# A change to a kernel

A Trainium2 kernel in raw Bass. Each change is traced through the code before it is run; then its result is given, and at the end why.

## The inputs

From the reference program:

~~~python
kernel_name = 'mk_prb_d1_jaxref_r8_51bd08'
~~~

The reference program's inputs, by name, type and shape:

~~~text
L0_attn_x: float32 [16, 256, 128]
L0_attn_W_q: float32 [128, 128]
L0_attn_W_k: float32 [128, 128]
L0_attn_W_v: float32 [128, 128]
L0_attn_W_o: float32 [128, 128]
L0_attn_gn_weight: float32 [128]
L0_attn_gn_bias: float32 [128]
L0_ffn_norm_w: float32 [128]
L0_ffn_w_macro: float32 [4, 128]
L0_ffn_w_micro: float32 [4, 2, 128]
L0_ffn_w1: float32 [8, 256, 128]
L0_ffn_w2: float32 [8, 128, 256]
~~~

## The kernel

This version passes the check below. Parts that the changes do not touch are left out, as marked.

~~~python
from contextlib import ExitStack
import concourse.bass as bass
from concourse import mybir
F32 = mybir.dt.float32
F32R = mybir.dt.float32r
ALU = mybir.AluOpType
ACT = mybir.ActivationFunctionType
AX_X = mybir.AxisListType.X
P = 128
B, T, D = 16, 256, 128
H = 16
DH = D // H
GH = 4
G = H // GH
TB = T // P
ITEM = 512
TI = ITEM // P
NI = B * T // ITEM
SLOTS = 2 * NI
E = 8
NG, PG = 4, 2
F = 256
FC = F // P
K = E * FC
LAG = 3
SCORE_AT = 5
RING = 4
NR = NG + E
LN_EPS = 1e-5
RMS_EPS = 1e-6
TOPK_EPS = 1e-9
LNBUF = 4
CONST = {}
_at = 0
for _name, _w in (("ident", P), ("earlier", NG * NG), ("wins_needed", NG), ("minus_half", 8),
                  ("over_d", 4), ("rms_eps", 4), ("kdecay_tok", P), ("qdecay", P), ("headmask", P), ("headmean", P),
                  ("blockmask", GH), ("decay", H * P)):
    CONST[_name] = (_at, _at + _w)
    _at += _w
NCONST = _at
NFIRST = CONST["kdecay_tok"][0]
NSECOND = CONST["decay"][0]
WPROJ = 1 + K // 4
WGROUPS = 2 + 2 * K // 4
LN_OPS = TI + 6
DOWN_AT = (1, 4, 6, 8)
COMBINE_AT = 3
CBC_PARTS = 4
ROUTER_OPS = 24
ROUTER_PARTS = 15
ROUTER_AT = 7
V_COPIES = 3
GN_OPS = 13
COPIES = 3
ROWS = 32 * COPIES
def constants():
    import numpy as np
    c = np.zeros((P, NCONST), np.float32)
    def put(name, a):
        lo, hi = CONST[name]
        c[:, lo:hi] = np.asarray(a, np.float64).reshape(a.shape[0], -1)
    head = np.arange(P) // DH
    gamma = 1.0 - 2.0 ** (-5.0 - np.arange(H))
    g = gamma[head][:, None]
    put("ident", np.eye(P))
    same = (head[:, None] == head[None, :]).astype(float)
    put("headmask", same)
    put("headmean", same / DH)
    put("kdecay_tok", (g ** -np.arange(P)[None, :]).T)
    put("qdecay", g ** np.arange(P, T)[None, :] / np.sqrt(DH))
    ahead = np.arange(P)[None, :] - np.arange(P)[:, None]
    put("decay", np.where(ahead[:, None, :] >= 0,
                          gamma[None, :, None] ** np.maximum(ahead, 0)[:, None, :], 0.0) / np.sqrt(DH))
    put("blockmask", (head[:, None] % GH == np.arange(GH)[None, :]).astype(float))
    put("earlier", np.tile((np.arange(NG)[:, None] > np.arange(NG)[None, :]).astype(float)[None], (P, 1, 1)))
    put("wins_needed", np.tile(np.arange(NG)[None] - 1.0, (P, 1)))
    put("over_d", np.full((P, 4), 1.0 / D))
    put("rms_eps", np.full((P, 4), RMS_EPS))
    put("minus_half", np.full((P, 8), -0.5))
    return c
def at(i, per_slot, nth):
    return i * per_slot + nth
def down_groups(k):
    return sum(a <= k for a in DOWN_AT)
def block_of(n):
    return (n - 1 if n < WPROJ else n - WPROJ - 1) * 4
def wait(eng, sem, value):
    if isinstance(value, int) and value <= 0:
        return
    eng.wait_ge(sem, value)
def program(nc, x, w_q, w_k, w_v, w_o, gn_weight, gn_bias, norm_w, w_macro, w_micro, w1, w2, const, out):
    z_dram = nc.dram_tensor("z_rounds", (2 * NI * ITEM, D), F32, kind="Internal").ap()
    xa_dram = nc.dram_tensor("x_plus_attn", (B * T, D), F32, kind="Internal").ap()
    c_dram = nc.dram_tensor("combine", (SLOTS * E * TI, P), F32, kind="Internal").ap()
    x_rows = x.rearrange("b t d -> (b t) d")
    out_rows = out.rearrange("b t d -> (b t) d")
    def item_rows(rows, i):
        return rows[bass.ds(i * ITEM, ITEM), :].rearrange("(t p) d -> p t d", p=P)
    def batch_rows(rows, b):
        return rows[bass.ds(b * T, T), :].rearrange("(t p) d -> p t d", p=P)
    with ExitStack() as ctx:
        def sb(name, shape, dt=F32):
            return ctx.enter_context(nc.sbuf_tensor(name, shape, dt))
        def bank(name):
            return ctx.enter_context(nc.psum_tensor(name, [P, 512], F32))
        def sem(name):
            return ctx.enter_context(nc.semaphore(name))
        cst = sb("cst", [P, NCONST])
        def const_of(name):
            return cst[:, CONST[name][0]:CONST[name][1]]
        ident = const_of("ident")
        vecs = sb("vecs", [P, 3])
        norm_col, gnw_col, gnb_col = (vecs[:, n:n + 1] for n in range(3))
        wnat = sb("wnat", [P, 4, D])
        rnat = sb("rnat", [NR, D])
        spare = sb("spare", [P, 2])
        wpr_hi = sb("wpr_hi", [P, 3, D], F32R)
        wpr_lo = sb("wpr_lo", [P, 3, D], F32R)
        wo = sb("wo", [P, D])
        router_w = sb("router_w", [P, 2 * NR], F32R)
        w1hi = sb("w1hi", [P, K, P], F32R)
        w1lo = sb("w1lo", [P, K, P], F32R)
        w2hi = sb("w2hi", [P, K, P], F32R)
        w2lo = sb("w2lo", [P, K, P], F32R)
        xln = sb("xln", [P, LNBUF, TI, D])
        w1nat = sb("w1nat", [P, K, D])
        w2nat_sb = sb("w2nat", [P, E, F])
        w2nat = w2nat_sb[:]
        def w2nat_block(c):
            return w2nat_sb[:, c // FC, (c % FC) * P:(c % FC + 1) * P]
        stats = sb("stats", [P, TI, 6])
        ln = sb("ln", [P, 6, TI])
        zt = sb("zt", [P, TI, D])
        zn = sb("zn", [P, TI, D])
        ms = sb("ms", [P, 3, TI])
        rstd = sb("rstd", [P, TI])
        zhi = sb("zhi", [P, 2, ITEM], F32R)
        zlo = sb("zlo", [P, 2, ITEM], F32R)
        logit = sb("logit", [P, TI, NR])
        rt = sb("rt", [P, 24, TI * NG])
        beats = sb("beats", [P, 3, TI, NG, NG])
        combine = sb("combine_tok", [P, NG, PG, TI])
        combine_T = sb("combine_T", [E * TI, P])
        cbc = sb("cbc", [P, 2, E, ITEM])
        hf = sb("hf", [P, RING, ITEM])
        hhi = sb("hhi", [P, RING, ITEM], F32R)
        hlo = sb("hlo", [P, RING, ITEM], F32R)
        prod = sb("prod", [P, 2, ITEM])
        acc = sb("acc", [P, 2, ITEM])
        base = sb("base", [P, TI, D])
        xa_in = sb("xa_in", [P, TI, D])
        res = sb("res", [P, TI, D])
        xt = sb("xt", [P, TB, D])
        xres = sb("xres", [P, TB, D])
        xhi = sb("xhi", [P, T], F32R)
        xlo = sb("xlo", [P, T], F32R)
        split = sb("split", [P, COPIES, 2 * T], F32R)
        stack = sb("stack", [ROWS, G, 2 * T], F32R)
        qblk = sb("qblk", [ROWS, G, GH, T], F32R)
        q1 = sb("q1", [P, P])
        vpad = sb("vpad", [P, TB, G, GH, GH, DH])
        v0 = sb("v0", [P, P])
        k0 = sb("k0", [P, P])
        state = sb("state", [P, P])
        A = [w1nat[:].rearrange("p (g h) q -> p g h q", g=G),
             w2nat_sb[:].rearrange("p e (a q) -> p (e a) q", q=P).rearrange("p (g h) q -> p g h q", g=G)]
        gst = sb("gst", [P, 6])
        gsq = sb("gsq", [P, 4])
        gmv = sb("gmv", [P, 2])
        ghm = sb("ghm", [P, 2])
        gv = sb("gv", [P, 7])
        ynT = wnat[:, 0:2, :].rearrange("p a n -> p (a n)")
        xa_out = wnat[:, 2:4, :]
        up = [bank(f"up{n}") for n in range(2)]
        down = [bank(f"down{n}") for n in range(2)]
        m0, m1, pp, yy = bank("m0"), bank("m1"), bank("pp"), bank("yy")
        wbank = [yy, down[0], down[1], m0, m1]
        s_const0 = sem("s_const0")
        s_const = sem("s_const")
        s_decay = sem("s_decay")
        s_vecs = sem("s_vecs")
        s_vecs2 = sem("s_vecs2")
        s_wnat = sem("s_wnat")
        s_rnat = sem("s_rnat")
        s_w1nat = sem("s_w1nat")
        s_w2nat = sem("s_w2nat")
        s_xln = sem("s_xln")
        s_zt = sem("s_zt")
        s_xt = sem("s_xt")
        s_xres = sem("s_xres")
        s_base = sem("s_base")
        s_xa_in = sem("s_xa_in")
        s_cbc = sem("s_cbc")
        s_cbc_first = [sem(f"s_cbc_first{n}") for n in range(CBC_PARTS)]
        s_z_stored = sem("s_z_stored")
        s_piece_stored = sem("s_piece_stored")
        s_xa_stored = sem("s_xa_stored")
        s_c_stored = sem("s_c_stored")
        s_wtp = sem("s_wtp")
        s_whi = sem("s_whi")
        s_wlo = sem("s_wlo")
        s_ln = sem("s_ln")
        s_ln_step = sem("s_ln_step")
        s_ln_var = sem("s_ln_var")
        s_ln_pow = sem("s_ln_pow")
        s_ln_centred = sem("s_ln_centred")
        s_sq = sem("s_sq")
        s_ms = sem("s_ms")
        s_rstd = sem("s_rstd")
        s_zn = sem("s_zn")
        s_zT = sem("s_zT")
        s_zhi = sem("s_zhi")
        s_zlo = sem("s_zlo")
        s_logit = sem("s_logit")
        s_logit_sb = sem("s_logit_sb")
        s_router = sem("s_router")
        s_tanh = sem("s_tanh")
        s_cT = sem("s_cT")
        s_cT_sb = sem("s_cT_sb")
        s_up = sem("s_up")
        s_hf = sem("s_hf")
        s_hhi = sem("s_hhi")
        s_hlo = sem("s_hlo")
        s_down = sem("s_down")
        s_prod = sem("s_prod")
        s_acc = sem("s_acc")
        s_fin = sem("s_fin")
        s_fin_sum = sem("s_fin_sum")
        s_fin_out = sem("s_fin_out")
        s_xT = sem("s_xT")
        s_xhi = sem("s_xhi")
        s_xlo = sem("s_xlo")
        s_proj = sem("s_proj")
        s_high = sem("s_high")
        s_low = sem("s_low")
        s_stack = [sem(f"s_stack{g}") for g in range(G)]
        s_qblk = sem("s_qblk")
        s_kvq = sem("s_kvq")
        s_v_sb = sem("s_v_sb")
        s_k0 = sem("s_k0")
        s_state = sem("s_state")
        s_state_sb = sem("s_state_sb")
        s_score = sem("s_score")
        s_A = sem("s_A")
        s_av = sem("s_av")
        s_gn = sem("s_gn")
        s_gn_ps = sem("s_gn_ps")
        s_gn_mean = sem("s_gn_mean")
        s_gn_stats = sem("s_gn_stats")
        s_yn = sem("s_yn")
        s_wo = sem("s_wo")
        s_wo_sb = sem("s_wo_sb")
        s_zero = sem("s_zero")
        s_zero_wide = sem("s_zero_wide")
        def bank_of(n):
            return wbank[n] if n < WPROJ else yy
        def z_of(j):
            return xln[:, j] if isinstance(j, int) and j < 2 else zt[:]
        def buf_of(c, par):
            return xln[:, c] if isinstance(c, int) else xln[:, 1 - par]
        def slots_of(eng, slot, pairs_alone=0):
            slot(0, 0, first=True)
            with eng.Fori(0, NI // 4) as it:
                slot(it * 2 + 1, 1, norm=True)
                slot(it * 2 + 2, 0, norm=True)
            with eng.Fori(NI // 4, NI // 2) as it:
                slot(it * 2 + 1, 1)
                slot(it * 2 + 2, 0)
            with eng.Fori(NI // 2, NI - 1 - pairs_alone) as it:
                slot(it * 2 + 1, 1, second=True)
                slot(it * 2 + 2, 0, second=True)
            for i in range(SLOTS - 1 - 2 * pairs_alone, SLOTS - 1):
                slot(i, i % 2, second=True)
            slot(SLOTS - 1, 1, second=True, last=True)
        block = ctx.enter_context(nc.Block())
        @block.sync
        def _(sp):
            def load_piece(c, par):
                sp.dma_start(buf_of(c, par), item_rows(x_rows, c)).then_inc(s_xln, 16)
            def store_piece(c, par):
                sp.wait_ge(s_ln, at(c, 1, 1))
                stored = s_z_stored if isinstance(c, int) and c == 0 else s_piece_stored
                sp.dma_start(item_rows(z_dram, c), buf_of(c, par)).then_inc(stored, 16)
            load_piece(0, 0)
            sp.dma_start(rnat[0:NG, :], w_macro).then_inc(s_rnat, 16)
            sp.dma_start(rnat[NG:NR, :], w_micro.rearrange("g e d -> (g e) d")).then_inc(s_rnat, 16)
            for n, w in enumerate((w_q, w_k, w_v, w_o)):
                sp.dma_start(wnat[:, n, :], w).then_inc(s_wnat, 16)
            sp.wait_ge(s_xln, 16)
            load_piece(1, 0)
            sp.dma_start(w2nat, w2.rearrange("e d f -> d e f")).then_inc(s_w2nat, 16)
            sp.dma_start(cst[:, NFIRST:NSECOND], const[:, NFIRST:NSECOND]).then_inc(s_const, 16)
            for c in (2, 3):
                sp.wait_ge(s_xln, at(c, 16, 0))
                load_piece(c, 0)
            sp.dma_start(vecs[:, 1:2], gn_weight.rearrange("(p o) -> p o", o=1)).then_inc(s_vecs2, 16)
            sp.dma_start(vecs[:, 2:3], gn_bias.rearrange("(p o) -> p o", o=1)).then_inc(s_vecs2, 16)
            sp.dma_start(cst[:, NSECOND:], const[:, NSECOND:]).then_inc(s_decay, 16)
            sp.dma_start(xres[:], batch_rows(x_rows, 0)).then_inc(s_xres, 16)
            store_piece(0, 0)
            def load_item(j):
                sp.wait_ge(s_zn, at(j, 1, 0))
                sp.dma_start(zt[:], item_rows(z_dram, j)).then_inc(s_zt, 16)
            def stack_group(b, g):
                wait(sp, s_score, at(b, TB * G, g + 1 - G))
                if g == 0:
                    sp.wait_ge(s_low, at(b, 1, 1))
                for c in range(COPIES):
                    sp.dma_start(stack[32 * c:32 * c + 32, g, :].bitcast(F32), split[32 * g:32 * g + 32, c, :].bitcast(F32))\
                        .then_inc(s_stack[g], 16)
            def combine_rows(j):
                return c_dram[bass.ds(j * (E * TI), E * TI), :]
            def spread_store(j):
                sp.wait_ge(s_cT_sb, at(j, 1, 1))
                sp.dma_start(combine_rows(j), combine_T[:]).then_inc(s_c_stored, 16)
            def spread_load(j, par, prods, signals):
                wait(sp, s_prod, prods)
                sp.wait_ge(s_c_stored, (j + 1) * 16)
                flat = combine_rows(j).rearrange("(o r) p -> o (r p)", o=1)
                dst = cbc[:, par].rearrange("p e t -> p (e t)")
                step = E * ITEM // len(signals)
                for n, signal in enumerate(signals):
                    cols = slice(n * step, (n + 1) * step)
                    sp.dma_start(dst[:, cols], flat[:, cols].broadcast_to([P, step])).then_inc(signal, 16)
            for g in range(G):
                stack_group(0, g)
            spread_store(0)
            spread_load(0, 0, 0, s_cbc_first)
            store_piece(1, 0)
            def finish_loads(i, second):
                sp.dma_start(base[:], item_rows(z_dram, i)).then_inc(s_base, 16)
                if isinstance(i, int) and i == SLOTS - 1:
                    sp.wait_ge(s_xa_stored, (B - 1) * 16)
                    sp.dma_start(xa_in[:, 0:TB, :], batch_rows(xa_dram, B - 2)).then_inc(s_xa_in, 16)
                elif second:
                    sp.wait_ge(s_xa_stored, (i - NI) * 32 + 32)
                    sp.dma_start(xa_in[:], item_rows(xa_dram, i - NI)).then_inc(s_xa_in, 16)
            def finish_store(i, second):
                if second:
                    sp.wait_ge(s_fin_out, at(i - NI, 1, 1))
                else:
                    sp.wait_ge(s_fin_sum, at(i, 1, 1))
                dst = item_rows(out_rows, i - NI) if second else item_rows(z_dram, i + NI)
                sp.dma_start(dst, res[:]).then_inc(s_z_stored, 16)
            def store_retention(b):
                sp.wait_ge(s_wo_sb, at(b, 1, 1))
                sp.dma_start(batch_rows(xa_dram, b), xa_out).then_inc(s_xa_stored, 16)
            def slot(i, par, first=False, norm=False, second=False, last=False):
                if norm:
                    c = i + 3
                    sp.wait_ge(s_piece_stored, at(c, 16, -32))
                    load_piece(c, par)
                if not first:
                    finish_loads(i - 1, second)
                if not last:
                    sp.wait_ge(s_xT, at(i, 1, 1))
                    if first:
                        sp.wait_ge(s_z_stored, 16)
                    sp.dma_start(xt[:], batch_rows(z_dram, i + 1)).then_inc(s_xt, 16)
                if not first:
                    store_retention(i - 1)
                    sp.dma_start(xres[:], batch_rows(x_rows, i)).then_inc(s_xres, 16)
                if first:
                    store_piece(2, 0)
                    sp.wait_ge(s_piece_stored, 32)
                    load_item(2)
                elif norm:
                    j = i + 2
                    sp.wait_ge(s_piece_stored, at(j, 16, 0))
                    load_item(j)
                elif not last and not (isinstance(i, int) and i == SLOTS - 2):
# ... lines 372 to 397 left out
        def _(pe):
            pe.wait_ge(s_const0, 16)
            def weights(n):
# ... lines 401 to 404 left out
                if n == 0:
                    pe.wait_ge(s_rnat, 32)
                    mm = pe.transpose(o[:, 0:NR], rnat[:, :], ident[0:NR, 0:NR])
                elif n == WPROJ:
                    pe.wait_ge(s_wnat, 64)
                    for m in range(4):
                        mm = pe.transpose(o[:, m * P:(m + 1) * P], wnat[:, m, :], ident)
                else:
                    pe.wait_ge(s_w1nat if n < WPROJ else s_w2nat, 16)
                    for m in range(4):
                        c = block_of(n) + m
                        src = w1nat[:, c, :] if n < WPROJ else w2nat_block(c)
                        mm = pe.transpose(o[:, m * P:(m + 1) * P], src, ident)
                mm.then_inc(s_wtp, 1)
            def prep_transpose(j, par):
                pe.wait_ge(s_zn, at(j, 1, 1))
                if not (isinstance(j, int) and j == 0):
                    pe.wait_ge(s_v_sb, at(j, V_COPIES, 0))
                    pe.wait_ge(s_k0, at(j, 2, 0))
                for t in range(TI):
                    mm = pe.transpose(pp[:, t * P:(t + 1) * P], zn[:, t, :], ident)
                mm.then_inc(s_zT, 1)
            def prep_logits(j, par):
                pe.wait_ge(s_zlo, at(j, 1, 1))
                for t in range(TI):
                    toks = slice(t * P, (t + 1) * P)
                    pe.matmul(pp[:, t * P:t * P + 2 * NR], zhi[:, par, toks], router_w[:],
                              start=True, stop=False, skip_group_check=True)
                    mm = pe.matmul(pp[:, t * P:t * P + NR], zlo[:, par, toks], router_w[:, 0:NR],
                                   start=False, stop=True, skip_group_check=True)
                mm.then_inc(s_logit, 1)
            def prep_combine(j, o):
                pe.wait_ge(s_router, at(j, ROUTER_OPS, ROUTER_OPS))
                pe.transpose(o[0:E * TI, 0:P], combine[:].rearrange("p g k t -> p (g k t)"), ident)\
                    .then_inc(s_cT, 1)
            def expert_up(i, par, k):
                if k == 0:
                    pe.wait_ge(s_zlo, at(i, 1, 1))
                wait(pe, s_hhi, at(i, K, k - 1))
                o = up[k % 2][:, :]
                pe.matmul(o, w1hi[:, k, :], zhi[:, par, :], start=True, stop=False)
                pe.matmul(o, w1lo[:, k, :], zhi[:, par, :], start=False, stop=False)
                pe.matmul(o, w1hi[:, k, :], zlo[:, par, :], start=False, stop=True).then_inc(s_up, 1)
            def expert_down(i, k):
                e, first = k // FC, k % FC == 0
                pe.wait_ge(s_hlo, at(i, K, k + 1))
                if first:
                    wait(pe, s_prod, at(i, E, e - 1))
                o = down[e % 2][:, :]
                pe.matmul(o, w2hi[:, k, :], hhi[:, k % RING, :], start=first, stop=False)
                pe.matmul(o, w2lo[:, k, :], hhi[:, k % RING, :], start=False, stop=False)
                pe.matmul(o, w2hi[:, k, :], hlo[:, k % RING, :], start=False, stop=not first)\
                    .then_inc(s_down, 1)
            def finish(i, par):
                pe.wait_ge(s_acc, at(i, E - 1, E - 1))
                pe.wait_ge(s_logit_sb, min(i + 3, SLOTS) if isinstance(i, int) else at(i, 1, 3))
                for t in range(TI):
                    mm = pe.transpose(pp[:, t * P:(t + 1) * P], acc[:, par, t * P:(t + 1) * P], ident)
                mm.then_inc(s_fin, 1)
            def ret_transpose(i, o):
# ... lines 465 to 474 left out
                for t in range(TB):
                    mm = pe.transpose(o[:, t * P:(t + 1) * P], src[:, t, :], ident)
                mm.then_inc(s_xT, 1)
            def split_product(o, w_hi, w_lo, m_hi, m_lo):
                pe.matmul(o, w_hi, m_hi, start=True, stop=False, skip_group_check=True)
                pe.matmul(o, w_lo, m_hi, start=False, stop=False, skip_group_check=True)
                return pe.matmul(o, w_hi, m_lo, start=False, stop=True, skip_group_check=True)
            def ret_kvq(i):
                if isinstance(i, int) and i == 0:
                    pe.wait_ge(s_logit_sb, 1)
                else:
                    pe.wait_ge(s_cT_sb, at(i, 1, 1))
                kv_hi, kv_lo = (w[:, 1:3, :].rearrange("p a n -> p (a n)") for w in (wpr_hi, wpr_lo))
                split_product(pp[:, 0:2 * P], xhi[:, 0:P], xlo[:, 0:P], kv_hi, kv_lo)
                split_product(pp[:, 2 * P:3 * P], xhi[:, P:T], xlo[:, P:T], wpr_hi[:, 2, :], wpr_lo[:, 2, :])
                split_product(pp[:, 3 * P:4 * P], wpr_hi[:, 0, :], wpr_lo[:, 0, :], xhi[:, P:T], xlo[:, P:T])\
                    .then_inc(s_kvq, 1)
            def ret_proj(i, o):
                pe.wait_ge(s_xlo, at(i, 1, 1))
                if isinstance(i, int) and i == 0:
                    pe.wait_ge(s_whi, WPROJ + 1)
                    pe.wait_ge(s_wlo, WPROJ + 1)
                elif isinstance(i, int) and i == 1:
                    pe.wait_ge(s_logit_sb, 2)
                else:
                    pe.wait_ge(s_fin_sum, at(i - 1, 1, 0))
                split_product(o[:, 0:T], wpr_hi[:, 0, :], wpr_lo[:, 0, :], xhi[:], xlo[:])
                split_product(o[:, T:2 * T], wpr_hi[:, 1, :], wpr_lo[:, 1, :], xhi[:], xlo[:]).then_inc(s_proj, 1)
            def ret_state(i):
                pe.wait_ge(s_k0, at(i, 2, 2))
                pe.wait_ge(s_v_sb, at(i, V_COPIES, V_COPIES))
                if isinstance(i, int) and i == B - 1:
                    pe.wait_ge(s_wo_sb, i)
                else:
                    pe.wait_ge(s_xlo, at(i, 1, 2))
                pe.matmul(yy[:, T:T + P], k0[:], v0[:], start=True, stop=True).then_inc(s_state, 1)
            def ret_score(i, t, g):
                n = t * G + g
                if t == 0:
                    pe.wait_ge(s_qblk, at(i, G, g + 1))
                wait(pe, s_A, at(i, TB * G, n - 1))
                pe.matmul((m1, m0)[g % 2][:, :], stack[:, g, T + t * P:T + (t + 1) * P],
                          qblk[:, g, :, t * P:(t + 1) * P], start=True, stop=True).then_inc(s_score, 1)
            def ret_av(i, t):
                pe.wait_ge(s_A, at(i, TB * G, (t + 1) * G))
                o = yy[:, t * P:(t + 1) * P]
                if t == 0:
                    pe.wait_ge(s_state_sb, at(i, 1, 1))
                else:
                    pe.matmul(o, state[:], q1[:], start=True, stop=False, skip_group_check=True)
                for h in range(GH):
                    for g in range(G):
                        mm = pe.matmul(yy[32 * g:32 * g + 32, t * P:(t + 1) * P],
                                       vpad[:, t, g, h, :, :].rearrange("p a b -> p (a b)"),
                                       A[t][:, g, h, :], start=(t == 0 and h == 0), stop=(h == GH - 1),
                                       tile_position=(0, 32 * g), skip_group_check=True)
                mm.then_inc(s_av, 1)
            def ret_head_mean(i):
                pe.wait_ge(s_gn, at(i, GN_OPS, 6))
                pe.matmul(yy[:, T:T + 2], const_of("headmean"), ghm[:], start=True, stop=True)\
                    .then_inc(s_gn_ps, 1)
            def ret_out(i):
                pe.wait_ge(s_yn, at(i, 1, 1))
                for t in range(TB):
                    mm = pe.matmul(yy[:, T + t * P:T + (t + 1) * P], ynT[:, t * P:(t + 1) * P], wo[:],
                                   start=True, stop=True)
                mm.then_inc(s_wo, 1)
            for n in range(WPROJ):
                weights(n)
            prep_transpose(0, 0)
            weights(WPROJ)
            pe.wait_ge(s_whi, WPROJ)
            pe.wait_ge(s_wlo, WPROJ)
            ret_transpose(0, m0)
            ret_proj(0, m1)
            def slot(i, par, first=False, norm=False, second=False, last=False):
                for k in range(K):
                    expert_up(i, par, k)
                    if k >= LAG:
                        if first and (k - LAG) % 4 == 0:
                            pe.wait_ge(s_wlo, WPROJ + 2 + (k - LAG) // 4)
                        expert_down(i, k - LAG)
                    elif not first:
                        expert_down(i - 1, k - LAG + K)
                    if first:
                        if k == 0:
                            prep_logits(0, 0)
                        if k == COMBINE_AT + 1:
                            pe.wait_ge(s_cT_sb, 1)
                        if k in DOWN_AT:
                            weights(WPROJ + 1 + DOWN_AT.index(k))
                        if k == COMBINE_AT:
                            pe.wait_ge(s_whi, WPROJ + 1 + down_groups(k))
                            pe.wait_ge(s_wlo, WPROJ + 1 + down_groups(k))
                            prep_combine(0, yy)
                    if k == (2 if first else 1):
                        ret_kvq(i)
                    if k == 2 and not first:
                        ret_head_mean(i - 1)
                    if k == 6 and not first:
                        ret_out(i - 1)
                    if k == 11:
                        ret_state(i)
                    if not last:
                        if k == 9:
                            ret_transpose(i + 1, yy)
                        if k == 12:
                            ret_proj(i + 1, pp)
                        if k == 3:
                            prep_transpose(i + 1, 1 - par)
                        if k == 5:
                            prep_logits(i + 1, 1 - par)
                    if k == 8 and not first:
                        finish(i - 1, 1 - par)
                    if SCORE_AT <= k < SCORE_AT + TB * G:
                        ret_score(i, (k - SCORE_AT) // G, (k - SCORE_AT) % G)
                    if k == 13:
                        ret_av(i, 0)
                    if k == 15 and not last:
                        pe.wait_ge(s_low, at(i, 1, 2))
                        prep_combine(i + 1, pp)
                    if k == (14 if last else 15):
                        ret_av(i, 1)
            slots_of(pe, slot)
            for k in range(K - LAG, K):
                expert_down(SLOTS - 1, k)
                if k == K - 2:
                    ret_head_mean(B - 1)
            ret_out(B - 1)
            finish(SLOTS - 1, 1)
        @block.scalar
        def _(act):
            act.dma_start(cst[:, 0:NFIRST], const[:, 0:NFIRST]).then_inc(s_const0, 16)
            act.dma_start(w1nat[:], w1.rearrange("e (c p) d -> p (e c) d", p=P)).then_inc(s_w1nat, 16)
            act.dma_start(vecs[:, 0:1], norm_w.rearrange("(p o) -> p o", o=1)).then_inc(s_vecs, 16)
            def weights(n):
                act.wait_ge(s_wtp, n + 1)
                if n == 0:
                    dst, src = router_w[:, 0:NR], wbank[0][:, 0:NR]
                elif n == WPROJ:
                    src = bank_of(n)
                    act.activation(wo[:], src[:, 3 * P:], ACT.Copy)
                    dst, src = wpr_hi[:].rearrange("p a n -> p (a n)"), src[:, 0:3 * P]
                else:
                    c = block_of(n)
                    dst = (w1hi if n < WPROJ else w2hi)[:, c:c + 4, :].rearrange("p a n -> p (a n)")
                    src = bank_of(n)[:, :]
                act.activation(dst, src, ACT.Copy).then_inc(s_whi, 1)
            def prep_square(j):
                if isinstance(j, int) and j < 2:
                    act.wait_ge(s_ln, j + 1)
                else:
                    act.wait_ge(s_zt, at(j - 2, 16, 16))
                wait(act, s_zT, at(j, 1, 0))
                for t in range(TI):
                    last = act.activation(zn[:, t, :], z_of(j)[:, t, :], ACT.Square, accum_out=ms[:, 0, t:t + 1])
                last.then_inc(s_sq, 1)
            def prep_high(j, par):
                act.wait_ge(s_zT, at(j, 1, 1))
                wait(act, s_up, at(j, K, -K))
                act.activation(zhi[:, par, :], pp[:, :], ACT.Copy, scale=norm_col).then_inc(s_zhi, 1)
            def router_tanh(j):
                act.wait_ge(s_router, at(j, ROUTER_OPS, 5))
                act.activation(rt[:, 6, :], rt[:, 5, :], ACT.Tanh, scale=0.5).then_inc(s_tanh, 1)
                act.activation(rt[:, 7, :], rt[:, 3, :], ACT.Abs).then_inc(s_tanh, 1)
                act.wait_ge(s_tanh, at(j, 3, 2))
                act.activation(rt[:, 8, :], rt[:, 7, :], ACT.Tanh, scale=0.5).then_inc(s_tanh, 1)
            def prep_combine(j, src):
                act.wait_ge(s_cT, at(j, 1, 1))
                wait(act, s_c_stored, at(j, 16, 0))
                act.activation(combine_T[:], src[0:E * TI, 0:P], ACT.Copy).then_inc(s_cT_sb, 1)
            def hidden(i, k):
                act.wait_ge(s_up, at(i, K, k + 1))
                wait(act, s_hlo, at(i, K, k + 1 - RING))
                act.activation(hf[:, k % RING, :], up[k % 2][:, :], ACT.Silu).then_inc(s_hf, 1)
                wait(act, s_down, at(i, K, k + 1 - RING))
                act.activation(hhi[:, k % RING, :], up[k % 2][:, :], ACT.Silu).then_inc(s_hhi, 1)
            def ret_xT(i, src):
                act.wait_ge(s_xT, at(i, 1, 1))
                wait(act, s_kvq, at(i, 1, 0))
                act.activation(xhi[:], src[:, 0:T], ACT.Copy).then_inc(s_xhi, 1)
            def ret_high(i, src):
                act.wait_ge(s_proj, at(i, 1, 1))
                for g in range(G):
                    wait(act, s_stack[g], at(i, 16 * COPIES, 0))
                act.activation(split[:, 0, :], src[:, :], ACT.Copy)
                act.activation(split[:, 1, 0:T], src[:, 0:T], ACT.Copy)
                act.activation(split[:, 2, T:], src[:, T:], ACT.Copy).then_inc(s_high, 1)
            def ret_v(i):
                act.wait_ge(s_kvq, at(i, 1, 1))
                wait(act, s_av, at(i, TB, 0))
                for t in range(TB):
                    src = pp[:, (t + 1) * P:(t + 2) * P].rearrange("p (g h d) -> p g h d", g=G, h=GH)
                    flat = vpad[:, t].rearrange("p g h a d -> p g (h a) d")[:, :, ::GH + 1, :]
                    act.activation(flat, src, ACT.Copy).then_inc(s_v_sb, 1)
                act.activation(v0[:], pp[:, P:2 * P], ACT.Copy).then_inc(s_v_sb, 1)
            def ret_mean(i):
                act.wait_ge(s_gn_ps, at(i, 1, 1))
                wait(act, s_gn, at(i, GN_OPS, 0))
                act.activation(gmv[:], yy[:, T:T + 2], ACT.Copy, scale=0.5).then_inc(s_gn_mean, 1)
            def ret_norm(i):
                act.wait_ge(s_gn, at(i, GN_OPS, GN_OPS))
                wait(act, s_wo, at(i, 1, 0))
                act.activation(ynT, yy[:, 0:T], ACT.Identity, scale=gv[:, 2:3], bias=gv[:, 3:4])\
                    .then_inc(s_yn, 1)
            act.wait_ge(s_zero, 1)
            act.activation(spare[:, 1:2], spare[:, 0:1], ACT.Silu)
            weights(0)
            prep_square(0)
            for n in range(1, WPROJ):
                weights(n)
            act.wait_ge(s_vecs, 16)
            prep_high(0, 0)
            weights(WPROJ)
            ret_xT(0, m0)
            ret_high(0, m1)
            act.wait_ge(s_zero_wide, 1)
            def slot(i, par, first=False, norm=False, second=False, last=False):
                for k in range(K):
                    hidden(i, k)
                    if first:
                        if k in DOWN_AT:
                            weights(WPROJ + 1 + DOWN_AT.index(k))
                        if k == 1:
                            router_tanh(0)
                        if k == COMBINE_AT:
                            prep_combine(0, yy)
                    if k == 0 and first:
                        prep_square(1)
                    if k == 13 and not (isinstance(i, int) and i >= SLOTS - 2):
                        prep_square(i + 2)
                    if k == (2 if first else 1):
                        ret_v(i)
                    if k == 2 and not first:
                        ret_mean(i - 1)
                    if k == 4 and not first:
                        ret_norm(i - 1)
                    if not last:
                        if k == 3:
                            prep_high(i + 1, 1 - par)
                        if k == 8:
                            router_tanh(i + 1)
                        if k == 15:
                            prep_combine(i + 1, pp)
                        if k == 9:
                            ret_xT(i + 1, yy)
                        if k == 12:
                            ret_high(i + 1, pp)
            slots_of(act, slot, pairs_alone=1)
            ret_mean(B - 1)
            ret_norm(B - 1)
        @block.vector
        def _(dve):
            def layernorm_stats(c, par):
                def need(n):
                    dve.wait_ge(s_ln_step, at(c, LN_OPS, n))
                x = buf_of(c, par)
                dve.wait_ge(s_xln, at(c, 16, 16))
                if not (isinstance(c, int) and c <= 1):
                    dve.wait_ge(s_ln, at(c, 1, 0))
                for t in range(TI):
                    dve.bn_stats(stats[:, t, :], x[:, t, :]).then_inc(s_ln_step, 1)
                me, ve, mo, vo = (stats[:, :, f] for f in (1, 2, 4, 5))
                mean2, diff, v2, sq, var, mean = (ln[:, f, :] for f in range(6))
                need(TI)
                dve.tensor_tensor(diff, me, mo, ALU.subtract).then_inc(s_ln_step, 1)
                dve.tensor_tensor(v2, ve, vo, ALU.add).then_inc(s_ln_step, 1)
                dve.tensor_tensor(mean2, me, mo, ALU.add).then_inc(s_ln_step, 1)
                need(TI + 2)
                dve.tensor_tensor(sq, diff, diff, ALU.mult).then_inc(s_ln_step, 1)
                dve.tensor_scalar(v2, v2, 1.0 / D, LN_EPS, ALU.mult, ALU.add).then_inc(s_ln_step, 1)
                need(TI + 5)
                dve.scalar_tensor_tensor(out=var, in0=sq, scalar=0.25, in1=v2, op0=ALU.mult, op1=ALU.add)\
                    .then_inc(s_ln_var, 1)
                dve.tensor_scalar(mean, mean2, 0.5, None, ALU.mult).then_inc(s_ln_step, 1)
            def layernorm_apply(c, par):
                x = buf_of(c, par)
                dve.wait_ge(s_ln_step, at(c, LN_OPS, LN_OPS))
                dve.wait_ge(s_ln_pow, at(c, 1, 1))
                for t in range(TI):
                    last = dve.tensor_scalar(x[:, t, :], x[:, t, :], ln[:, 5, t:t + 1],
                                             ln[:, 0, t:t + 1], ALU.subtract, ALU.mult)
                last.then_inc(s_ln, 1)
            def weights(n):
                dve.wait_ge(s_whi, n + 1)
                if n == WPROJ:
                    dst, hi = (w[:].rearrange("p a n -> p (a n)") for w in (wpr_lo, wpr_hi))
                    src = bank_of(n)[:, 0:3 * P]
                elif n == 0:
                    dst, src, hi = router_w[:, NR:], wbank[0][:, 0:NR], router_w[:, 0:NR]
                else:
                    c = block_of(n)
                    his, los = (w1hi, w1lo) if n < WPROJ else (w2hi, w2lo)
                    dst, hi = (a[:, c:c + 4, :].rearrange("p a n -> p (a n)") for a in (los, his))
                    src = bank_of(n)[:, :]
                dve.tensor_tensor(dst, src, hi.bitcast(F32), ALU.subtract).then_inc(s_wlo, 1)
            dve.memset(spare[:], 0.0).then_inc(s_zero, 1)
            def prep_low(j, par):
                dve.wait_ge(s_zhi, at(j, 1, 1))
                dve.scalar_tensor_tensor(out=zlo[:, par, :], in0=pp[:, :], scalar=norm_col,
                                         in1=zhi[:, par, :].bitcast(F32), op0=ALU.mult, op1=ALU.subtract)\
                    .then_inc(s_zlo, 1)
            def prep_logits(j):
                dve.wait_ge(s_logit, at(j, 1, 1))
                both = pp[:, :].rearrange("p (t c) -> p t c", t=TI)
                dve.tensor_reduce(logit[:], both[:, :, 0:2 * NR].rearrange("p t (s r) -> p t r s", s=2), AX_X,
                                  ALU.add).then_inc(s_logit_sb, 1)
            def row(n):
                return rt[:, n, :].rearrange("p (t g) -> p t g", t=TI)
            def one(n):
                return rt[:, n, 0:TI]
            def wide(ap):
                return ap.unsqueeze(2).broadcast_to([P, TI, NG])
            def router(j, part):
                m = logit[:, :, 0:NG]
                u = logit[:, :, NG:NR].rearrange("p t (g k) -> p t g k", k=PG)
                picked = combine[:].rearrange("p g k t -> p k t g")
                def need(n):
                    dve.wait_ge(s_router, at(j, ROUTER_OPS, n))
                if part == 0:
                    dve.wait_ge(s_logit_sb, at(j, 1, 1))
                    dve.tensor_reduce(one(0), m, AX_X, ALU.max).then_inc(s_router, 1)
                    dve.tensor_tensor(beats[:, 0], m.unsqueeze(3).broadcast_to([P, TI, NG, NG]),
                                      m.unsqueeze(2).broadcast_to([P, TI, NG, NG]), ALU.is_gt)\
                        .then_inc(s_router, 1)
                    dve.tensor_tensor(row(3), u[:, :, :, 0], u[:, :, :, 1], ALU.subtract)\
# ... lines 801 to 805 left out
                    need(2)
                    early = const_of("earlier").rearrange("p (o i j) -> p o i j", o=1, i=NG)\
                        .broadcast_to([P, TI, NG, NG])
                    dve.tensor_tensor(beats[:, 1], beats[:, 0], early, ALU.mult).then_inc(s_router, 1)
                if part == 1:
# ... lines 811 to 816 left out
                if part == 3:
                    need(8)
                    dve.tensor_tensor(row(10), row(9),
                                      const_of("wins_needed").unsqueeze(1).broadcast_to([P, TI, NG]),
                                      ALU.is_ge).then_inc(s_router, 1)
                if part == 4:
# ... lines 823 to 867 left out
            def low(i, k):
                dve.wait_ge(s_hhi, at(i, K, k + 1))
                wait(dve, s_down, at(i, K, k + 1 - RING))
                dve.tensor_tensor(hlo[:, k % RING, :], hf[:, k % RING, :],
                                  hhi[:, k % RING, :].bitcast(F32), ALU.subtract).then_inc(s_hlo, 1)
            def weigh(i, par, e):
                dve.wait_ge(s_down, at(i, K, FC * (e + 1)))
# ... lines 875 to 885 left out
            def finish(i):
                dve.wait_ge(s_fin, at(i, 1, 1))
                dve.wait_ge(s_base, at(i, 16, 16))
                dve.wait_ge(s_z_stored, at(i, 16, 16))
                flat = res[:].rearrange("p t d -> p (t d)")
                dve.tensor_tensor(flat, pp[:, :], base[:].rearrange("p t d -> p (t d)"), ALU.add)\
                    .then_inc(s_fin_sum, 1)
            def ret_xlo(i, src):
                dve.wait_ge(s_xhi, at(i, 1, 1))
                dve.tensor_tensor(xlo[:], src[:, 0:T], xhi[:].bitcast(F32), ALU.subtract).then_inc(s_xlo, 1)
            def ret_low(i, src):
                dve.wait_ge(s_high, at(i, 1, 1))
                dve.tensor_tensor(split[:, 2, 0:T], src[:, 0:T], split[:, 0, 0:T].bitcast(F32), ALU.subtract)
                dve.tensor_tensor(split[:, 1, T:], src[:, T:], split[:, 0, T:].bitcast(F32), ALU.subtract)\
                    .then_inc(s_low, 1)
            def ret_k0_q1(i):
                dve.wait_ge(s_v_sb, at(i, V_COPIES, V_COPIES))
                wait(dve, s_av, at(i, TB, 0))
                dve.tensor_tensor(k0[:], pp[:, 0:P], const_of("kdecay_tok"), ALU.mult).then_inc(s_k0, 1)
                dve.tensor_tensor(q1[:], pp[:, 3 * P:4 * P], const_of("qdecay"), ALU.mult).then_inc(s_k0, 1)
            def ret_state(i):
                dve.wait_ge(s_state, at(i, 1, 1))
                dve.tensor_tensor(state[:], yy[:, T:T + P], const_of("headmask"), ALU.mult)\
                    .then_inc(s_state_sb, 1)
            def ret_mask(i, n):
                dve.wait_ge(s_score, at(i, TB * G, n + 1))
                t, g = n // G, n % G
                if isinstance(i, int) and i == 0 and n == 0:
                    dve.wait_ge(s_decay, 16)
                dve.tensor_tensor(A[t][:, g].rearrange("p h q -> p (h q)"), (m1, m0)[g % 2][:, :],
                                  const_of("decay")[:, g * GH * P:(g + 1) * GH * P], ALU.mult)\
                    .then_inc(s_A, 1)
            def ret_stats(i):
                dve.wait_ge(s_av, at(i, TB, TB))
                wait(dve, s_yn, at(i, 1, 0))
                dve.bn_stats(gst[:], yy[:, 0:T]).then_inc(s_gn_stats, 1)
            def ret_residual(i):
                dve.wait_ge(s_wo, at(i, 1, 1))
                dve.wait_ge(s_xres, at(i, 16, 16))
                wait(dve, s_xa_stored, at(i, 16, 0))
                dve.tensor_tensor(xa_out.rearrange("p t d -> p (t d)"), yy[:, T:2 * T],
                                  xres[:].rearrange("p t d -> p (t d)"), ALU.add).then_inc(s_wo_sb, 1)
# ... lines 928 to 997 left out
        def _(pool):
            half = const_of("minus_half")
            pool.memset(vpad[:].rearrange("p t g h a d -> p (t g h a d)"), 0.0).then_inc(s_zero_wide, 1)
            pool.wait_ge(s_const0, 16)
            def layernorm(c):
                pool.wait_ge(s_ln_var, at(c, 1, 1))
                pool.wait_ge(s_ln_step, at(c, LN_OPS, LN_OPS))
                pool.tensor_tensor(ln[:, 0, :], ln[:, 4, :], half[:, 0:TI], ALU.pow).then_inc(s_ln_pow, 1)
            def layernorm_apply(c, par):
                x = buf_of(c, par)
                mean, rstd = (ln[:, n, :].unsqueeze(2).broadcast_to([P, TI, D]) for n in (5, 0))
                pool.wait_ge(s_ln_pow, at(c, 1, 1))
                pool.tensor_tensor(x, x, mean, ALU.subtract).then_inc(s_ln_centred, 1)
                pool.wait_ge(s_ln_centred, at(c, 1, 0))
                pool.tensor_tensor(x, x, rstd, ALU.mult).then_inc(s_ln, 1)
            def prep_norm(j):
                pool.wait_ge(s_sq, at(j, 1, 1))
                pool.tensor_tensor(ms[:, 1, :], ms[:, 0, :], const_of("over_d"), ALU.mult).then_inc(s_ms, 1)
                pool.wait_ge(s_ms, at(j, 2, 1))
                pool.tensor_tensor(ms[:, 2, :], ms[:, 1, :], const_of("rms_eps"), ALU.add).then_inc(s_ms, 1)
                pool.wait_ge(s_ms, at(j, 2, 2))
                pool.tensor_tensor(rstd[:], ms[:, 2, :], half[:, 0:TI], ALU.pow).then_inc(s_rstd, 1)
                pool.wait_ge(s_rstd, at(j, 1, 1))
                pool.tensor_tensor(zn[:], z_of(j), rstd[:].unsqueeze(2).broadcast_to([P, TI, D]), ALU.mult)\
                    .then_inc(s_zn, 1)
            def add(i, par, e):
                pool.wait_ge(s_prod, at(i, E, e + 1))
                if e > 1:
                    pool.wait_ge(s_acc, at(i, E - 1, e - 1))
                pool.tensor_tensor(acc[:, par, :], acc[:, par, :], prod[:, e % 2, :], ALU.add)\
                    .then_inc(s_acc, 1)
            def finish(i):
                pool.wait_ge(s_fin_sum, at(i, 1, 1))
                pool.wait_ge(s_xa_in, at(i - NI, 16, 16))
                if isinstance(i, int) and i == SLOTS - 1:
                    pool.wait_ge(s_wo_sb, B)
                    pool.tensor_tensor(res[:, 0:TB, :], res[:, 0:TB, :], xa_in[:, 0:TB, :], ALU.add)
                    pool.tensor_tensor(res[:, TB:, :], res[:, TB:, :], xa_out, ALU.add).then_inc(s_fin_out, 1)
                else:
                    pool.tensor_tensor(res[:], res[:], xa_in[:], ALU.add).then_inc(s_fin_out, 1)
# ... lines 1038 to 1042 left out
                def need(n):
                    pool.wait_ge(s_gn, at(i, GN_OPS, n))
# ... lines 1045 to 1055 left out
                def need(n):
                    pool.wait_ge(s_gn, at(i, GN_OPS, n))
# ... lines 1058 to 1070 left out
            def spread_queries(i, g):
                pool.wait_ge(s_stack[g], at(i, 16 * COPIES, 16 * COPIES))
                if isinstance(i, int) and i == 0 and g == 0:
                    pool.wait_ge(s_const, 16)
                if g == 0:
                    wait(pool, s_score, at(i, TB * G, 0))
                pool.tensor_tensor(qblk[:, g], stack[:, g, 0:T].bitcast(F32).unsqueeze(1).broadcast_to([ROWS, GH, T]),
                                   const_of("blockmask")[0:ROWS].unsqueeze(2).broadcast_to([ROWS, GH, T]), ALU.mult)\
                    .then_inc(s_qblk, 1)
# ... lines 1080 to 1108 left out
_INS = ["L0_attn_x", "L0_attn_W_q", "L0_attn_W_k", "L0_attn_W_v", "L0_attn_W_o", "L0_attn_gn_weight",
        "L0_attn_gn_bias", "L0_ffn_norm_w", "L0_ffn_w_macro", "L0_ffn_w_micro", "L0_ffn_w1", "L0_ffn_w2"]
def kernel(**inputs):
# ... lines 1112 to 1117 left out
    for name in _INS:
        a = _np.ascontiguousarray(inputs[name])
        arrays[f"in_{name}_dram"] = a
        args.append(nc.dram_tensor(f"in_{name}_dram", a.shape, _mybir.dt.from_np(a.dtype), kind="ExternalInput").ap())
    arrays["constants_dram"] = constants()
    args.append(nc.dram_tensor("constants_dram", (P, NCONST), F32, kind="ExternalInput").ap())
    args.append(nc.dram_tensor("out_0_dram", (B, T, D), F32, kind="ExternalOutput").ap())
# ... lines 1125 to 1128 left out
~~~

## The check

Each version is built for the chip and then run in the instruction-level simulator with its race detector on. The run must end, and the outputs must be finite and agree with the reference within bounds. A version can fail by a data race, a semaphore race, a deadlock, NaN or inf, wrong values, a read of memory that it has not written, or a refusal by the build. The simulator fills memory that was never written with NaN and refuses most reads of bytes that still belong to an earlier tile.

## Change 1, to the kernel above

~~~diff
--- before.py
+++ after.py
@@ -22,9 +22,9 @@
 F = 256
 FC = F // P
 K = E * FC
-LAG = 3
+LAG = 4
 SCORE_AT = 5
-RING = 4
+RING = 5
 NR = NG + E
 LN_EPS = 1e-5
 RMS_EPS = 1e-6
~~~

### Trace

1. The hunk, line by line.
 - `LAG = 3` → `4`: the distance from `expert_up` to `expert_down`. It touches `down`, `s_down`, the `s_wlo` wait in the first slot, and the tail loop `range(K - LAG, K)`.
 - `RING = 4` → `5`: the shapes of `hf`, `hhi`, `hlo`, their index `k % RING`, and the reuse waits `k + 1 - RING` on `s_hlo` and `s_down`.

2. Space. The three rings grow from 8192 to 10240 bytes per partition each, 6144 in all. Running total in bytes:
 - `cst` 10912, through `router_w`: 17172.
 - Four expert weights 32768: 49940.
 - `xln`, `w1nat`, `w2nat`: 74516.
 - `stats` through `rstd`: 78868.
 - `zhi`, `zlo`: 87060.
 - `logit` through `combine_T`: 90196.
 - `cbc` 32768: 122964.
 - Rings 30720: 153684.
 - `prod`, `acc`: 161876.
 - `base`, `xa_in`, `res`: 168020.
 - `xt` through `xlo`: 172116.
 - `split`, `stack`, `qblk`: 202836.
 - The rest: 209064.

 The Trainium skill's SBUF page gives about 208 KiB usable. That leaves about 3,800, before small padding, so no refusal for space is shown.

3. Does the longer lag deadlock? Let n = 16i + k. `expert_up` n waits for `s_hhi` n−1. `hidden` n needs `s_hlo` and `s_down` at n−4, so downs 0..n−5. Down n−5 is issued right after up n−1, before up n. Down n−4 needs `s_hlo` n−3, whose `low` needs only `s_down` n−8. At n=5: up 5 waits `s_hhi` 4, `hidden(0,5)` waits `s_down` 1, and down 0 came at k=4. The printed cycle advances.

4. First slot, weights. `(k - LAG) % 4 == 0` now fires at k=4, 8, 12, asking for `WPROJ + 2`, `+3`, `+4`. Under LAG 3 it also fired at k=15, asking for `+5`. That last wait is gone: downs 12..15 of slot 0 run in slot 1, where `first` is false. Is the last `w2lo` group still ordered? Down 12 waits `s_hlo` 13; the vector loop that issues that `low` and the last `weights` is left out, so its relative place is not visible. A possible lost order, not settled here.

5. Ring within one slot. k=5 reuses index 0, last used by k=0. `hidden(0,5)` waits `s_hlo >= 1` and then `s_down >= 1`, exactly the readers of entry 0. k=9 reuses index 4 and waits for 5, the readers of k=4. The in-slot arithmetic agrees.

6. Ring across slots. Do the waits, which count n, match the index, which restarts with k? K = E·FC = 16. With RING 4, 16 % 4 = 0, so n % 4 equals k % 4. With RING 5, 15 % 5 = 0 and the next slot's k=0 is also 0: consecutive n, one entry.

7. Follow `hidden(1,0)`, n=16. It waits `s_up` 17 and `wait(act, s_hlo, at(i, K, k + 1 - RING))` = 12, then writes `hf[:, 0]`. The reader of the old `hf[:, 0]` is `low(0,15)`, which produces `s_hlo` 16. Could `s_up` 17 imply it? `expert_up(1,0)` waits `s_hhi` 15 and `s_zlo` for item 1; neither implies `low(0,15)`. Just before it on PE is down 11, which needs only `s_hlo` 12. `low(0,15)` itself becomes ready only at `s_hhi` 16, incremented by the scalar instruction that precedes `hidden(1,0)`, apart from side work. So scalar's write of `hf[:, 0]` and vector's read of it have no order in the printed lines.

8. The same for `hhi[:, 0]`. `hidden(1,0)` waits `s_down` 12 before its write. `expert_down(0,15)`, which reads `hhi[:, 0]`, is issued at slot 1, k=3, after `expert_up(1,3)`. That up waits `s_hhi` 18, so 17 is already past: the value for n=15 has always been replaced before its down reads it. `low(1,0)` waits `s_down` 12 and writes `hlo[:, 0]` likewise, ahead of down 15. The product for expert 7 of slot 0 takes slot 1's hidden block 0, and every slot boundary repeats this. The write of `hhi` by `hidden(1,0)` is also unordered against `low(0,15)` reading it.

9. Remaining places. The tail loop runs downs 12..15, matching `expert_down(i - 1, k - LAG + K)`; the head-mean at `K - 2` lies inside it. `finish` at k=8 comes after down 15 at k=3. The caller of `weigh` is left out. These show no earlier fault.

10. Weighing. The ring no longer divides K, so the first slot boundary has unordered accesses to `hf[:, 0]` and `hhi[:, 0]`, and values are lost there on every schedule. With the race detector on, the unordered pair is met during the run, before outputs can be compared. The forecast is a data race, with wrong values behind it.

Verdict before the run: it fails with a data race (chance of passing: 2 in 100).

### Result

The version failed with a data race.

~~~text
RaceCondition: Single-core race (core 0)
WRITE(hf) without proper synchronization with prior op READ(hf) which is DVE instruction #150, but this WRITE is only synchronized with DVE instructions through #146.
Prior Instruction I-5362 : DVE TensorTensor wait:S[s_down]>=11 out=[dt.float32r@hlo_set:[[2560, 128], [1, 512]]] in=[dt.float32@hf_set:[[2560, 128], [1, 512]], dt.float32@hhi_set:[[2560, 128], [1, 512]]] op=AluOpType.subtract  update:S[s_hlo]++1
Current Instruction I-3640 : ACT Activation wait:S[s_hlo]>=R[Activation_tmp_3637] out=[dt.float32@hf_set:[[2560, 128], [1, 512]]] in=[dt.float32@up0_set:[[512, 128], [1, 512]], 0, 1, 0] func=ActivationFunctionType.Silu  update:S[s_hf]++1
~~~

## Trying a fix

Steps 6 to 8 found it: the unsynchronized ACT write of `hf` meets DVE read #150, covered only through #146. `RING = 5` is the faulty line; 4 divides `K`, whereas 8 exceeds step 2's space. `LAG = 4` stays, and step 4's lost `s_wlo` wait is restored.

~~~diff
--- before.py
+++ after.py
@@ -25,5 +25,5 @@
 LAG = 4
 SCORE_AT = 5
-RING = 5
+RING = 4
 NR = NG + E
 LN_EPS = 1e-5
@@ -554,4 +554,6 @@
                         if first and (k - LAG) % 4 == 0:
                             pe.wait_ge(s_wlo, WPROJ + 2 + (k - LAG) // 4)
+                        if first and k == K - 1:
+                            pe.wait_ge(s_wlo, WGROUPS)
                         expert_down(i, k - LAG)
                     elif not first:
~~~

Counts and entries agree again across slots. The new risk is `LAG` equal to `RING`: `hidden` k needs down k-4, which PE issues right after up k and which needs only `low` k-4, so the printed cycle advances. The restored wait asks for 10, as at k=15 before. Space returns to the passing total. The vector loop's placement of `weigh` is left out and could still bring a deadlock, though a shift by one is likely harmless. Chance of passing: 80 in 100.

The patched version passed the check.

The run confirms that `LAG = 4` passes with `RING = 4`; the patched version was not run on a chip. This cures the fault and gives up the fifth ring entry. Whether the wait for `WGROUPS` was needed is unproven: step 4 rests on left-out lines, and no run tested it alone. "which needs only `low` k-4" is false: even downs also wait `s_prod`, and slot 0 adds `s_wlo` waits.

## Why change 1 failed

The waits count the running number 16i + k, while `k % RING` restarts with k in each slot, so RING has to divide K = 16. The rule comes from the code. Before the change, `hidden(1,0)` waited for 13, the reader of block 12, the previous user of entry 0. A chip would be harmed too, since `hhi[:, 0]` is overwritten before `expert_down(0,15)` reads it (chip not run).

The trace in hindsight. Steps 6 and 7 decided it: 15 % 5 = 0, and a wait of 12 against the 16 needed.

Step 7 is false in "Just before it on PE is down 11": at k == 15 `prep_combine(i + 1, pp)` and `ret_av(i, 1)` come between, with waits on `s_low`, `s_router` and `s_A`. Scalar's own `prep_combine` was only called "side work". The message settles that none of them orders the pair.

Step 8 is false in "likewise, ahead of down 15": that is certain for `hhi` only. Down 15 waits `s_hlo` 16, and nothing printed makes `low(1,0)` come first.

Step 2's total, 209064, recounts, and the build went through. Step 4's lost `s_wlo` wait rested on left-out lines and stays open, since the patched version has a wait for the same count at k = 15. Step 3 is false in "whose `low` needs only `s_down` n−8": that `low` also waits for `s_hhi` n−3. The last run ended, so the longer lag does advance at `RING = 4`; at `RING = 5` the run stopped at the race and did not test this.

To carry over. When a ring's depth changes and its index restarts each slot while its waits count on across slots, check that the depth divides the slot's block count, and work the first reuse after the boundary by hand.
